# A change to a kernel

A Trainium2 kernel in raw Bass. Each change is traced through the code before it is run; then its result is given, and at the end why.

## The inputs

From the reference program:

~~~python
kernel_name = 'mk_flamingo_gated_d4_seqx_r4_1f1cdb'
~~~

The reference program's inputs, by name, type and shape:

~~~text
x: float32 [1, 2048, 256]
ctx_1024: float32 [1, 1601, 256]
mask_BxS2_if0: int32 [1, 1601]
mask_BxSxS2_bf0: bool [1, 2048, 1601]
mask_BxS2_bf0: bool [1, 1601]
g_xattn: float32 [4]
g_ffn: float32 [4]
L0_xattn_Wk: float32 [256, 256]
L0_xattn_bk: float32 [256]
L0_xattn_Wv: float32 [256, 256]
L0_xattn_bv: float32 [256]
L0_xattn_Wq: float32 [256, 256]
L0_xattn_bq: float32 [256]
L0_xattn_Woff: float32 [80, 256]
L0_xattn_boff: float32 [80]
L0_xattn_Wo: float32 [256, 256]
L0_xattn_bo: float32 [256]
L0_ffn_w1: float32 [1024, 256]
L0_ffn_conv_w: float32 [1024, 1, 3]
L0_ffn_conv_b: float32 [1024]
L0_ffn_w2: float32 [256, 1024]
L1_xattn_Wq: float32 [256, 256]
L1_xattn_bq: float32 [256]
L1_xattn_Wk: float32 [256, 256]
L1_xattn_bk: float32 [256]
L1_xattn_Wv: float32 [256, 256]
L1_xattn_bv: float32 [256]
L1_xattn_Wo: float32 [256, 256]
L1_xattn_bo: float32 [256]
L1_ffn_w_gate: float32 [1024, 256]
L1_ffn_w_up: float32 [1024, 256]
L1_ffn_w_down: float32 [256, 1024]
L2_xattn_Wq: float32 [256, 256]
L2_xattn_Wk: float32 [256, 256]
L2_xattn_Wv: float32 [256, 256]
L2_xattn_Wo: float32 [256, 256]
L2_ffn_shared_w1: float32 [1024, 256]
L2_ffn_shared_b1: float32 [1024]
L2_ffn_shared_w2: float32 [256, 1024]
L2_ffn_shared_b2: float32 [256]
L2_ffn_router_w: float32 [8, 256]
L2_ffn_router_b: float32 [8]
L2_ffn_spec_w1: float32 [8, 1024, 256]
L2_ffn_spec_b1: float32 [8, 1024]
L2_ffn_spec_w2: float32 [8, 256, 1024]
L2_ffn_spec_b2: float32 [8, 256]
L3_xattn_Wq: float32 [256, 256]
L3_xattn_Wkv: float32 [256, 512]
L3_xattn_Wout: float32 [256, 256]
L3_xattn_bout: float32 [256]
L3_ffn_router_w: float32 [8, 256]
L3_ffn_w1: float32 [8, 1024, 256]
L3_ffn_b1: float32 [8, 1024]
L3_ffn_w2: float32 [8, 256, 1024]
L3_ffn_b2: float32 [8, 256]
~~~

## The kernel

This version passes the check below. Parts that the changes do not touch are left out, as marked.

~~~python
P = 128
S = 2048
D = 256
DC = D // P
NT = S // P
CH = 512
NCH = S // CH
H = 16
HD = D // H
M = 1601
MT = (M + P - 1) // P
MPAD = MT * P
MW = MPAD // 4
NK = 5
NO = H * NK
# ... lines 16 to 21 stand in the diff
MASKED = -float(2 ** 30)
LOWEST = -3.0e38
# ... lines 24 to 26 left out
def make_env(nc, dram, keep):
    from concourse import mybir
    env = Env()
    env.nc, env.dram = nc, dram
    env.f32, env.bf16, env.fp8 = mybir.dt.float32, mybir.dt.bfloat16, mybir.dt.float8e4
    env.i32, env.u32, env.u8 = mybir.dt.int32, mybir.dt.uint32, mybir.dt.uint8
    env.ACT, env.ALU, env.AX = mybir.ActivationFunctionType, mybir.AluOpType, mybir.AxisListType
    f32, bf16 = env.f32, env.bf16
    def sb(name, shape, dt=f32):
        return keep.enter_context(nc.sbuf_tensor(name, shape, dt))
    env.X = sb("X", [P, NT, D])
    env.Y = sb("Y", [P, NT, D])
    env.YT = sb("YT", [P, DC, S])
    env.stats = sb("stats", [P, NT, 6])
    env.moments = sb("moments", [P, NT, 2])
    env.spread = sb("spread", [P, NT])
    env.rstd = sb("rstd", [P, NT])
    env.identity = sb("identity", [P, P])
    env.identity_b = sb("identity_b", [P, P], bf16)
    env.ones = sb("ones", [P, P])
    env.above_kq = sb("above_kq", [P, P], bf16)
    env.above_qk = sb("above_qk", [P, P], bf16)
    env.mask_diag = sb("mask_diag", [P, P], bf16)
    env.gates = sb("gates", [P, 8])
    env.tern = {"w1": sb("t_w1", [P, DC, F], bf16), "w2": sb("t_w2", [P, FT, D], bf16),
                "gate": sb("t_gate", [P, DC, F], bf16), "up": sb("t_up", [P, DC, F], bf16),
                "down": sb("t_down", [P, FT, D], bf16)}
    env.tern_scale = sb("tern_scale", [P, 8])
# ... lines 55 to 68 stand in the diff
    def dram_scratch(name, shape, dt=f32):
        return nc.dram_tensor(name, shape, dt, kind="Internal").ap()
    env.table = dram_scratch("kv_table", [MPAD * H, 4 * HD])
    env.q_parts = dram_scratch("q_parts", [H, PARTS, S], bf16)
    env.k_parts = [None] + [dram_scratch(f"k_parts{n}", [H, PARTS, w], bf16)
                            for n, w in ((1, MPAD), (2, MPAD), (3, M + S))]
# ... lines 75 to 80 stand in the diff
    u, v = env.ln_uses, env.ln_turns
    env.ln_uses += 1
    env.ln_turns += turned
    def vector(dve):
        with dve.Fori(0, NT, 1) as t:
            dve.bn_stats(env.stats[:, t, :], X[:, t, :]).then_inc(ln["stats"], 1)
        dve.wait_ge(ln["stats"], 2 * NT * u + NT)
        for t in range(NT):
            dve.bn_aggr(env.moments[:, t, :], env.stats[:, t, :]).then_inc(ln["stats"], 1)
# ... lines 90 to 119 left out
def bass_ds(start, size):
    import concourse.bass as bass
    return bass.ds(start, size)
def stage_prep(env, keep, scratch):
    ALU, ACT, dram = env.ALU, env.ACT, env.dram
    x_in, g_in, g_ready = env.sem("x_in"), env.sem("gates_in"), env.sem("gates_ready")
    zeroed, drawn = env.sem("const_zeroed"), env.sem("const_drawn")
    def sync(sp):
        sp.dma_start(env.X[:, :, :], dram["x"].rearrange("(t p) d -> p t d", p=P)).then_inc(x_in, 16)
        sp.dma_start(env.gates[:, 0:4], dram["g_xattn"].partition_broadcast(P)).then_inc(g_in, 16)
        sp.dma_start(env.gates[:, 4:8], dram["g_ffn"].partition_broadcast(P)).then_inc(g_in, 16)
        sp.wait_ge(x_in, 16)
    def gpsimd(pool):
# ... lines 133 to 139 left out
        pool.affine_select(env.mask_diag[:, :], env.mask_diag[:, :], [[-1, P]], ALU.not_equal, MASKED,
                           base=0, channel_multiplier=1).then_inc(drawn, 1)
        pool.affine_select(env.above_kq[:, :], env.above_kq[:, :], [[1, P]], ALU.is_ge, 1.0,
                           base=0, channel_multiplier=-1).then_inc(drawn, 1)
        pool.affine_select(env.above_qk[:, :], env.above_qk[:, :], [[-1, P]], ALU.is_ge, 1.0,
                           base=0, channel_multiplier=1).then_inc(drawn, 1)
        pool.wait_ge(drawn, 4)
        pool.tensor_copy(env.identity_b[:, :], env.identity[:, :]).then_inc(drawn, 1)
    def scalar(act):
# ... lines 149 to 154 stand in the diff
        sp.dma_start(env.dram["out"].rearrange("(t p) d -> p t d", p=P), env.X[:, :, :]).then_inc(stored, 16)
        sp.wait_ge(stored, 16)
    return {"sp": sync}
def stage_quant(env, keep, scratch):
    nc, ALU, ACT, f32 = env.nc, env.ALU, env.ACT, env.f32
    names = ("w1", "w2", "gate", "up", "down")
    cols = DC * F
# ... lines 162 to 166 left out
    summed, total, scale, coarse = (env.sem(n) for n in ("abs_summed", "abs_total", "w_scale", "w_rounded"))
    def sync(sp):
        for n, name in enumerate(names):
            if n >= 2:
                sp.wait_ge(coarse, 3 * (n - 1))
            sp.dma_start(raw[n % 2][:, :].rearrange("p (c f) -> p c f", c=(DC if name not in ("w2", "down") else FT)),
                         env.dram["t_" + name].rearrange("(c p) f -> p c f", p=P)).then_inc(loaded[n % 2], 16)
# ... lines 174 to 198 left out
    return {"sp": sync, "act": scalar, "pe": tensor, "dve": vector}
# ... lines 200 to 207 left out
    base = [DC * 4 * n for n in range(len(jobs))]
# ... lines 209 to 215 left out
        def body(job, half, chunk, k, u):
            weight, source, first, width = job[0:4]
            pe.wait_ge(whole_ready, u + 1)
            for c in range(DC):
                last = pe.matmul(env.PS[:, k, 0:width], weight[:, c, P * half:P * (half + 1)],
                                 source[:, c, bass_ds(chunk * width + first, width)], start=(c == 0), stop=(c == DC - 1))
            last.then_inc(projected, 1)
# ... lines 223 to 238 left out
        def body(job, half, chunk, k, u):
            w = job[3]
            dve.wait_ge(first_part, u + 1)
            dve.tensor_tensor(rest[:, 0:w], whole[k][:, 0:w], parts[k][:, 0, 0:w], ALU.subtract).then_inc(inner, 1)
            dve.wait_ge(inner, u * 2 + 1)
            dve.tensor_copy(parts[k][:, 1, 0:w], rest[:, 0:w]).then_inc(inner, 1)
            dve.wait_ge(inner, u * 2 + 2)
            dve.tensor_tensor(parts[k][:, 2, 0:w], rest[:, 0:w], parts[k][:, 1, 0:w], ALU.subtract).then_inc(split, 1)
            dve.wait_ge(split, u + 1)
# ... lines 248 to 274 left out
    env.CT = keep.enter_context(env.nc.sbuf_tensor("CT", [P, DC, MPAD + 4], env.f32))
# ... lines 276 to 278 left out
    def sync(sp):
        sp.wait_ge(zeroed, 1)
        for c in range(DC):
            sp.dma_start(env.CT[:, c, 2:2 + M], env.dram["ctxT"][P * c:P * (c + 1), :]).then_inc(loaded, 16)
        sp.wait_ge(loaded, 16 * DC)
    return {"dve": vector, "sp": sync}
def stage_kv(env, keep, scratch):
    nc, ACT, dram = env.nc, env.ACT, env.dram
# ... lines 287 to 292 left out
    w_in = [env.sem(f"kv_w_in{n}") for n in layers]
# ... lines 294 to 333 left out
    return {"sp": sync, "pe": tensor, "act": scalar, "dve": split["dve"]}
# ... lines 335 to 338 left out
def stage_attention(env, keep, scratch, n):
    from contextlib import ExitStack
    nc, ACT, ALU, AX, f32, bf16, dram, PS = env.nc, env.ACT, env.ALU, env.AX, env.f32, env.bf16, env.dram, env.PS
    own = n == 3
# ... lines 343 to 345 left out
    EXP_BANKS, PROB_SLOTS, MAX_SLOTS = 3, 8, 2
    MAX_COLS = 2 * CH
# ... lines 348 to 354 stand in the diff
    exp_units, exp_steps = [], []
    order = [(hh, t) for hh in range(2) for t in range(KT)]
# ... lines 357 to 382 left out
    NE_, NM_, NS_ = len(exp_units), len(max_units), len(order)
# ... lines 384 to 388 left out
    total = sum(cost(s) for s in exp_steps)
    both, at, k = [], 0.0, 0
# ... lines 391 to 402 left out
    first = ExitStack()
# ... lines 404 to 422 left out
    w_in, qb_ready, self_v, self_out = sem("w_in"), sem("qb_ready"), sem("self_v"), sem("self_out")
# ... lines 424 to 433 left out
    ln = layer_norm(env)
    gate = env.gates[:, n:n + 1]
# ... lines 436 to 694 left out
    hidden, union = sb("hidden", [P, NT]), sb("union", [P, M], env.bf16)
    loaded, ready, inner, key_in = sem("mask_loaded"), sem("mask_ready"), sem("mask_inner"), sem("mask_key_in")
    ALU, AX, dram = env.ALU, env.AX, env.dram
# ... lines 698 to 737 left out
    nc, ALU, AX = env.nc, env.ALU, env.AX
    words = S * M // 4 // P
    env.any_masked = keep.enter_context(nc.sbuf_tensor("any_masked", [1, 1], env.i32))
# ... lines 741 to 744 left out
    loaded, found, total, flag = (env.sem(f"flag_{x}") for x in ("loaded", "found", "total", "made"))
    def sync(sp):
        sp.dma_start(raw[:, :], env.dram["mask_words"].rearrange("(p w) -> p w", p=P)).then_inc(loaded, 16)
        sp.dma_start(raw_k[:, :], env.dram["mask_k"].unsqueeze(0)).then_inc(loaded, 16)
# ... lines 749 to 761 left out
    return {"sp": sync, "dve": vector, "pe": tensor}
def stage_sample_points(env, keep, scratch):
    nc, ACT, ALU, AX, f32, dram, PS = env.nc, env.ACT, env.ALU, env.AX, env.f32, env.dram, env.PS
    ALL = NT * NO
    def sb(name, shape, dt=f32, where=scratch):
        return where.enter_context(nc.sbuf_tensor(f"p_{name}", shape, dt))
    env.Q0 = sb("queries", [P, NT, D], where=keep)
    env.frac = sb("frac", [P, NT, NO], where=keep)
    env.rows = sb("rows", [P, NT + 1, NO], env.i32, where=keep)
# ... lines 771 to 780 left out
    w_in, valid_made, iota_made = env.sem("p_w_in"), env.sem("p_valid_made"), env.sem("p_iota_made")
# ... lines 782 to 784 left out
    chain = env.sem("p_chain")
    ln = layer_norm(env)
    LOADS = 9
    LINKS = 33
    env.rows_made = (chain, LINKS)
    def sync(sp):
        sp.dma_start(wkv[:, :, :], dram["wkv0"].rearrange("(c p) e -> p c e", p=P)).then_inc(w_in, 16)
        sp.dma_start(bkv_row[:, :], dram["bkv0"].unsqueeze(0)).then_inc(w_in, 16)
        sp.dma_start(wq[:, :, :], dram["wq0"].rearrange("(c p) e -> p c e", p=P)).then_inc(w_in, 16)
        sp.dma_start(bq_col[:, :], dram["bq0_col"]).then_inc(w_in, 16)
        sp.dma_start(bq_row[:, :], dram["bq0"].unsqueeze(0)).then_inc(w_in, 16)
        sp.dma_start(woff[:, :, :], dram["woff0"].rearrange("(c p) e -> p c e", p=P)).then_inc(w_in, 16)
        sp.dma_start(boff[:, :], dram["boff0"].partition_broadcast(P)).then_inc(w_in, 16)
        sp.dma_start(mask_i[:, :], dram["mask_len"].partition_broadcast(P)).then_inc(w_in, 32)
# ... lines 799 to 804 left out
    def gpsimd(pool):
        pool.memset(valid[:, :], 0.0).then_inc(valid_made, 1)
        pool.wait_ge(valid_made, 1)
        pool.memset(valid[:, 2:2 + M], 1.0).then_inc(valid_made, 1)
        pool.iota(pos[:, :].rearrange("p (t h k) -> p t h k", t=NT, h=H), [[P, NT], [0, H], [1, NK]],
                  base=-(NK + 1) // 2, channel_multiplier=1, allow_small_or_imprecise_dtypes=True).then_inc(iota_made, 1)
        pool.iota(head_no[:, :].rearrange("p (t h k) -> p t h k", t=NT, h=H), [[0, NT], [1, H], [0, NK]],
                  base=0, channel_multiplier=0, allow_small_or_imprecise_dtypes=True).then_inc(iota_made, 1)
# ... lines 813 to 873 left out
        def link(ins):
            count[0] += 1
            ins.then_inc(chain, 1)
            dve.wait_ge(chain, count[0])
# ... lines 878 to 917 left out
def stage_sample(env, keep, scratch):
    import concourse.bass as bass
    nc, ACT, ALU, AX, f32, dram, PS = env.nc, env.ACT, env.ALU, env.AX, env.f32, env.dram, env.PS
    def sb(name, shape, dt=f32):
        return scratch.enter_context(nc.sbuf_tensor(f"s_{name}", shape, dt))
# ... lines 923 to 925 left out
    got = [sb(f"got{k}", [P, NO, 4 * HD]) for k in range(2)]
    prod = sb("prod", [P, NO, HD])
    score, weight = sb("score", [P, NO]), sb("weight", [P, NO])
    best, total = sb("best", [P, H]), sb("total", [P, H])
    ctx, ctxT = [sb(f"ctx{k}", [P, D]) for k in range(2)], [sb(f"ctxT{k}", [P, DC, P]) for k in range(2)]
    w_in, b_ready, rows_copied, got_free = (env.sem(f"s_{x}") for x in ("w_in", "b_ready", "rows_copied", "got_free"))
    gathered = [env.sem(f"s_gathered{k}") for k in range(2)]
    chain, shifted, expd, ctx_ready, turned, turned_out, out_mm = (
        env.sem(f"s_{x}") for x in ("chain", "shifted", "expd", "ctx_ready", "turned", "turned_out", "out_mm"))
    def sync(sp):
        sp.dma_start(wo[:, :, :], dram["wo0"].rearrange("(c p) e -> p c e", p=P)).then_inc(w_in, 16)
        sp.dma_start(bo[:, :], dram["bo0"].partition_broadcast(P)).then_inc(w_in, 16)
    def gpsimd(pool):
        pool.sem_inc(got_free, 2)
        pool.wait_ge(*env.rows_made)
        pool.tensor_copy(rows_now[0][:, :], env.rows[:, 0, :]).then_inc(rows_copied, 1)
        with pool.Fori(0, NT // AHEAD, 1) as it:
            for k in range(AHEAD):
                tile = it * AHEAD + k
                pool.wait_ge(got_free, tile + 1)
                pool.wait_ge(rows_copied, tile + 1)
                pool.tensor_copy(rows_now[(k + 1) % AHEAD][:, :],
                                 env.rows[:, bass_ds(tile + 1, 1), :].rearrange("p o n -> p (o n)")).then_inc(rows_copied, 1)
                for j in range(NO):
                    pool.indirect_dma_start(out=got[k % 2][:, j, :], out_offset=None, in_=env.table,
                                            in_offset=bass.IndirectOffsetOnAxis(ap=rows_now[k][:, j:j + 1].bitcast(env.u32), axis=0),
                                            bounds_check=MPAD * H - 1, oob_is_err=False).then_inc(gathered[k % 2], 16)
    LINKS = 11
# ... lines 954 to 962 left out
                def link(ins):
                    count[0] += 1
                    ins.then_inc(chain, 1)
                    dve.wait_ge(chain, tile * LINKS + count[0])
# ... lines 967 to 1019 left out
    nc, ACT, ALU, AX, PS = env.nc, env.ACT, env.ALU, env.AX, env.PS
    ln = layer_norm(env, turned=False)
    Y, X = env.Y, env.X
    amax, scale, unit = sb("amax", [P, NT]), sb("scale", [P, NT]), sb("unit", [P, NT])
# ... lines 1024 to 1026 left out
    step, rounded, turned, ready = sem("q_step"), sem("q_rounded"), sem("q_turned"), sem("q_ready")
# ... lines 1028 to 1065 left out
    nc, ACT, ALU, AX, f32, bf16, dram, PS = env.nc, env.ACT, env.ALU, env.AX, env.f32, env.bf16, env.dram, env.PS
    def sb(name, shape, dt=f32, where=None):
        return (where or scratch).enter_context(nc.sbuf_tensor(f"c_{name}", shape, dt))
    def sem(name):
        return env.sem(f"c_{name}")
    from contextlib import ExitStack
    hidden = sb("hidden", [P, FT, S])
# ... lines 1073 to 1102 left out
    def sync(sp):
        sp.dma_start(taps[:, :, :], dram["conv_w"]).then_inc(par_in, 16)
        sp.dma_start(conv_b[:, :], dram["conv_b"]).then_inc(par_in, 16)
# ... lines 1106 to 1145 left out
        dve.tensor_scalar(worth[:, :], quant["unit"][:, :], env.tern_scale[:, 0:1], None, ALU.mult).then_inc(edges, 1)
# ... lines 1147 to 1200 left out
def stage_gated_ffn(env, keep, scratch):
    nc, ACT, ALU, AX, f32, bf16, PS = env.nc, env.ACT, env.ALU, env.AX, env.f32, env.bf16, env.PS
    def sb(name, shape, dt=f32):
        return scratch.enter_context(nc.sbuf_tensor(f"g_{name}", shape, dt))
    def sem(name):
        return env.sem(f"g_{name}")
# ... lines 1207 to 1210 left out
    hid = [sb(f"hid{k}", [P, F]) for k in range(2)]
# ... lines 1212 to 1214 left out
    consts, gate_mm, up_mm, relu_done, chain, hid_done, rounded, turned, turned_out, down_mm = (
        sem(x) for x in ("consts", "gate_mm", "up_mm", "relu_done", "chain", "hid_done", "rounded", "turned", "turned_out", "down_mm"))
    gate_bank = PS[:, 0:2, :].rearrange("p b c -> p (b c)")
    up_bank = PS[:, 2:4, :].rearrange("p b c -> p (b c)")
    LINKS = 6
# ... lines 1220 to 1222 left out
        def both(tile):
            for bank, name, free, signal in ((gate_bank, "gate", relu_done, gate_mm), (up_bank, "up", hid_done, up_mm)):
                pe.wait_ge(free, tile + 1)
                for b in range(2):
                    for c in range(DC):
                        last = pe.matmul(bank[:, CH * b:CH * (b + 1)], quant["ints"][:, c, bass_ds(tile * P, P)],
                                         env.tern[name][:, c, CH * b:CH * (b + 1)], start=(c == 0), stop=(c == DC - 1))
                last.then_inc(signal, 1)
# ... lines 1231 to 1257 left out
        def turn(tile, k):
            act.wait_ge(turned, tile + 1)
            act.activation(intsT[k][:, :, :], PS[:, 4 + k, :].bitcast(bf16).rearrange("p (f t) -> p f t", f=FT), ACT.Copy).then_inc(turned_out, 1)
# ... lines 1261 to 1272 left out
    def vector(dve):
        quant["vector"](dve)
        dve.wait_ge(quant["step"], 5)
        dve.tensor_scalar(g_worth[:, :], quant["unit"][:, :], env.tern_scale[:, 2:3], None, ALU.mult).then_inc(consts, 1)
        dve.tensor_scalar(u_worth[:, :], quant["unit"][:, :], env.tern_scale[:, 3:4], None, ALU.mult).then_inc(consts, 1)
# ... lines 1278 to 1282 left out
            def link(ins):
                count[0] += 1
                ins.then_inc(chain, 1)
                dve.wait_ge(chain, tile * LINKS + count[0])
# ... lines 1287 to 1309 left out
        hidden(NT - 1, 1)
        add(NT - 2, 0)
# ... lines 1312 to 1362 stand in the diff
        pe.wait_ge(*ln["yt"])
        for t in range(NT):
            for c in range(DC):
# ... lines 1366 to 1414 stand in the diff
        act.activation(prob[:, :, :], logit[:, :, :], ACT.Exp).then_inc(expd, 1)
        for g in range(NCH):
# ... lines 1417 to 1451 stand in the diff
        link(dve.tensor_reduce(total[:, :], prob[:, :, :], AX.X, ALU.add))
        link(dve.reciprocal(total[:, :], total[:, :]))
# ... lines 1454 to 1470 stand in the diff
            link(dve.tensor_scalar(total[:, :], total[:, :], 1e-8, None, ALU.add))
        link(dve.reciprocal(total[:, :], total[:, :]))
# ... lines 1473 to 1516 stand in the diff
                    eng.drain().then_inc(env.done[name], 1)
                for e in ENGINES:
                    entered[e] += e not in skip
                if name not in skip:
                    for e in ENGINES:
# ... lines 1522 to 1528 stand in the diff
            run("pe", pe)
        @block.scalar
        def _(act):
            run("act", act)
        @block.vector
        def _(dve):
# ... lines 1535 to 1539 left out
        def _(sp):
            run("sp", sp)
def ALL_STAGES(env, place, keep):
    from contextlib import ExitStack
    place(stage_prep)
    place(stage_mask_flag)
# ... lines 1546 to 1552 stand in the diff
    place(stage_attention, 2)
    place(stage_expert_ffn, 2)
    place(stage_attention, 3)
    place(stage_expert_ffn, 3)
    place(stage_store)
def layout(i):
# ... lines 1559 to 1567 stand in the diff
        return np.ascontiguousarray(a.reshape(a.shape[:-3] + (2 * D,)))
# ... lines 1569 to 1576 stand in the diff
        "x": a["x"][0], "ctxT": np.ascontiguousarray(a["ctx_1024"][0].T),
        "g_xattn": a["g_xattn"], "g_ffn": a["g_ffn"],
# ... lines 1579 to 1585 left out
        "wq1": t("L1_xattn_Wq"), "bq1": columns(a["L1_xattn_bq"]), "wk1": t("L1_xattn_Wk"), "bk1": columns(a["L1_xattn_bk"]),
        "wv1": t("L1_xattn_Wv"), "bv1": a["L1_xattn_bv"], "wo1": t("L1_xattn_Wo"), "bo1": a["L1_xattn_bo"],
# ... lines 1588 to 1601 stand in the diff
    import concourse.bacc as bacc
# ... lines 1603 to 1605 left out
    arrays, dram = {}, {}
    for name, a in layout(inputs).items():
        arrays["in_" + name] = a
        dram[name] = nc.dram_tensor("in_" + name, a.shape, mybir.dt.from_np(a.dtype), kind="ExternalInput").ap()
    dram["out"] = nc.dram_tensor("out_x", (S, D), mybir.dt.float32, kind="ExternalOutput").ap()
# ... lines 1611 to 1613 left out
~~~

## The check

Each version is built for the chip and then run in the instruction-level simulator with its race detector on. The run must end, and the outputs must be finite and agree with the reference within bounds. A version can fail by a data race, a semaphore race, a deadlock, NaN or inf, wrong values, a read of memory that it has not written, or a refusal by the build. The simulator fills memory that was never written with NaN and refuses most reads of bytes that still belong to an earlier tile.

## Change 1, to the kernel above

~~~diff
--- before.py
+++ after.py
@@ -16,6 +16,9 @@
 F = 1024
 FT = F // P
 E = 8
+SLOT = 256
+SLOTS = 2 * S // SLOT + E - 1
+W_ROW = DC * F + FT * D + FT
 PARTS = 6 * HD
 EPS = 1e-5
 ROUND = 12582912.0
@@ -55,14 +58,10 @@
     env.PS = keep.enter_context(nc.psum_tensor("PS", [P, 8, CH], f32))
     def sem(name):
         return keep.enter_context(nc.semaphore(name))
-    def shared_sem(name):
-        if name not in env.shared:
-            env.shared[name] = sem(name)
-        if name not in env.to_clear:
-            env.to_clear.append(name)
-        return env.shared[name]
-    env.sem, env.shared_sem = sem, shared_sem
-    env.shared, env.to_clear = {}, []
+    def stage_sem(name):
+        env.stage_sems.append(nc.alloc_semaphore(name=name))
+        return env.stage_sems[-1]
+    env.sem, env.stage_sems = stage_sem, []
     env.done = {e: sem(f"stage_done_{e}") for e in ENGINES}
     env.ln = {n: sem(f"ln_{n}") for n in ("stats", "var", "root", "rstd", "y", "transposed", "yt")}
     env.ln_uses = env.ln_turns = 0
@@ -75,6 +74,8 @@
     env.v_rows = [None] + [dram_scratch(f"v_rows{n}", [P, MT, D]) for n in (1, 2, 3)]
     env.neg_max = dram_scratch("neg_max", [H, S], bf16)
     env.heads_out = dram_scratch("heads_out", [2, D, S])
+    env.slots_in = dram_scratch("slots_in", [SLOTS * SLOT, D])
+    env.slots_out = dram_scratch("slots_out", [SLOTS * SLOT, D])
     return env
 def layer_norm(env, turned=True):
     X, Y, YT, ALU, ln = env.X, env.Y, env.YT, env.ALU, env.ln
@@ -149,6 +150,15 @@
         act.wait_ge(g_in, 32)
         act.activation(env.gates[:, :], env.gates[:, :], ACT.Tanh).then_inc(g_ready, 1)
     return {"sp": sync, "pool": gpsimd, "act": scalar}
+def stage_fill(env, keep, scratch):
+    filled = env.sem("slots_filled")
+    starts = range(0, SLOTS * SLOT, S)
+    def sync(sp):
+        for first in starts:
+            rows = min(S, SLOTS * SLOT - first)
+            sp.dma_start(env.slots_in[first:first + rows, :], env.dram["x"][0:rows, :]).then_inc(filled, 16)
+        sp.wait_ge(filled, 16 * len(starts))
+    return {"sp": sync}
 def stage_store(env, keep, scratch):
     stored = env.sem("x_stored")
     def sync(sp):
@@ -348,7 +358,7 @@
     def sb(name, shape, dt=f32, where=scratch):
         return where.enter_context(nc.sbuf_tensor(f"a{n}_{name}", shape, dt))
     def sem(name):
-        return env.shared_sem(f"attention_{name}")
+        return env.sem(f"a{n}_{name}")
     tiles = [(P * t, min(P, M - P * t), P * t if causal else 0, causal) for t in range(MT)]
     if own:
         tiles += [(M + P * t, P, P * t, True) for t in range(NT)]
@@ -1312,51 +1322,85 @@
         add(NT - 1, 1)
     return {"pe": tensor, "act": scalar, "dve": vector}
 def stage_expert_ffn(env, keep, scratch, n):
+    import concourse.bass as bass
     nc, ACT, ALU, AX, f32, dram, PS = env.nc, env.ACT, env.ALU, env.AX, env.f32, env.dram, env.PS
     shared = 1 if n == 2 else 0
     EX = E + shared
     def sb(name, shape, dt=f32):
         return scratch.enter_context(nc.sbuf_tensor(f"e{n}_{name}", shape, dt))
     def sem(name):
-        return env.shared_sem(f"experts_{name}")
-    w1 = [sb(f"w1_{k}", [P, DC, F]) for k in range(2)]
-    w2 = [sb(f"w2_{k}", [P, FT, D]) for k in range(2)]
-    b1 = [sb(f"b1_{k}", [P, FT]) for k in range(2)]
+        return env.sem(f"e{n}_{name}")
+    w = [sb(f"w{k}", [P, W_ROW]) for k in range(2)]
+    w1 = [t[:, 0:DC * F].rearrange("p (c f) -> p c f", c=DC) for t in w]
+    w2 = [t[:, DC * F:DC * F + FT * D].rearrange("p (f d) -> p f d", f=FT) for t in w]
+    b1 = [t[:, DC * F + FT * D:W_ROW] for t in w]
     b2 = sb("b2", [EX, D])
     router, router_b = sb("router", [P, DC, E]), sb("router_b", [P, E])
-    hid = [sb(f"hid{k}", [P, FT, CH]) for k in range(2)]
+    hid = [sb(f"hid{k}", [P, FT, CH if shared else SLOT]) for k in range(2)]
+    rows_in = [sb(f"rows_in{k}", [P, SLOT // P, D]) for k in range(2)]
+    slotT = [sb(f"slotT{k}", [P, DC, SLOT]) for k in range(2)]
+    rows_out = [sb(f"rows_out{k}", [P, SLOT // P, D]) for k in range(2)]
+    FETCH = 4
+    got = [sb(f"got{k}", [P, 2, D]) for k in range(FETCH)]
     logit, prob, rank, cmp_ = (sb(x, [P, NT, E]) for x in ("logit", "prob", "rank", "cmp"))
     best, total = sb("best", [P, NT]), sb("total", [P, NT])
     weight = sb("weight", [P, NT, EX])
     weightT = sb("weightT", [EX, S])
+    chosen = sb("chosen", [P, NT, E], env.bf16)
+    ones_b = sb("ones_b", [P, P], env.bf16)
+    before = sb("before", [P, NT + 1, E])
+    first_slot = sb("first_slot", [P, E + 1])
+    need, need_fix, need_i = sb("need", [P, E]), sb("need_fix", [P, E]), sb("need_i", [P, E], env.i32)
+    place, mine = sb("place", [P, NT, E]), [sb(f"mine{k}", [P, NT, E]) for k in range(2)]
+    place_f, place_i, part = sb("place_f", [P, 2, NT]), sb("place_i", [P, NT, 2], env.i32), sb("part", [P, NT, 2])
+    slot_no, past = sb("slot_no", [P, SLOTS]), sb("past", [P, SLOTS, E])
+    owner, owner_row = sb("owner", [P, SLOTS]), sb("owner_row", [P, SLOTS], env.i32)
     ln = layer_norm(env)
     par_in, chain, shifted, expd, logit_mm, weight_ready, turned, turned_out, bias_mm, x_bias = (
         sem(x) for x in ("par_in", "chain", "shifted", "expd", "logit_mm", "weight_ready", "turned", "turned_out", "bias_mm", "x_bias"))
-    w_in = [sem(f"w_in{k}") for k in range(2)]
-    hid_mm, hid_out, out_mm, out_done = (sem(x) for x in ("hid_mm", "hid_out", "out_mm", "out_done"))
+    chosen_ready, prefix_mm, placed, scattered, iota_made = (sem(x) for x in ("chosen_ready", "prefix_mm", "placed", "scattered", "iota_made"))
+    shared_in, hid_mm, hid_out, shared_mm, shared_done = (sem(x) for x in ("shared_in", "hid_mm", "hid_out", "shared_mm", "shared_done"))
+    rows_turned, slot_turned, slot_out, out_copied = (sem(x) for x in ("rows_turned", "slot_turned", "slot_out", "out_copied"))
+    w_in, x_in, out_stored = ([sem(f"{x}{k}") for k in range(2)] for x in ("w_in", "x_in", "out_stored"))
+    fetched, mixed = [sem(f"fetched{k}") for k in range(FETCH)], sem("mixed")
     gate = env.gates[:, 4 + n:5 + n]
     LOADS = 3 if shared else 2
-    UNITS = NCH * FT
-    def w_in_wait(e, k):
-        return (w_in[k], e * 24 + (48 if k == 0 else 24))
+    SHARED_HID = NCH * FT * shared
+    def both(eng, body, start, end):
+        with eng.Fori(start // 2, end // 2, 1) as it:
+            for k in range(2):
+                body(it * 2 + k, k, it)
+        if end % 2:
+            body(end - 1, 0, end // 2)
     def sync(sp):
         sp.dma_start(router[:, :, :], dram[f"router{n}"].rearrange("(c p) e -> p c e", p=P)).then_inc(par_in, 16)
         if shared:
             sp.dma_start(router_b[:, :], dram["router_b2"].partition_broadcast(P)).then_inc(par_in, 16)
+            sp.dma_start(w[1][:, :], dram["ew_2"][0:P, :]).then_inc(shared_in, 16)
         sp.dma_start(b2[:, :], dram[f"eb2_{n}"]).then_inc(par_in, 16)
-        def load(e, k, free):
-            if free is not None:
-                sp.wait_ge(out_mm, free)
-            sp.dma_start(b1[k][:, :], dram[f"eb1_{n}"][bass_ds(e * P, P), :]).then_inc(w_in[k], 16)
-            sp.dma_start(w1[k][:, :, :], dram[f"ew1_{n}"][bass_ds(e * D, D), :].rearrange("(c p) f -> p c f", p=P)).then_inc(w_in[k], 16)
-            sp.dma_start(w2[k][:, :, :], dram[f"ew2_{n}"][bass_ds(e * F, F), :].rearrange("(f p) d -> p f d", p=P)).then_inc(w_in[k], 16)
-        load(0, 0, None)
-        load(1, 1, None)
-        with sp.Fori(1, E // 2, 1) as it:
-            load(it * 2, 0, (it * 2 - 1) * NT + 8)
-            load(it * 2 + 1, 1, it * 2 * NT + 8)
+        sp.wait_ge(placed, 2)
+        sp.wait_ge(scattered, 2 * NT * 16)
+        def load(s, k, it):
+            row = sp.value_load(owner_row[0:1, bass_ds(s, 1)], min_val=0, max_val=(EX - 1) * P)
+            sp.wait_ge(slot_out, s + 1)
+            sp.dma_start(rows_in[k][:, :, :], env.slots_in[bass_ds(s * SLOT, SLOT), :].rearrange("(j p) d -> p j d", p=P)).then_inc(x_in[k], 16)
+            sp.dma_start(w[k][:, :], dram[f"ew_{n}"][bass_ds(row, P), :]).then_inc(w_in[k], 16)
+        def store(s, k):
+            sp.wait_ge(out_copied, s + 3)
+            sp.dma_start(env.slots_out[bass_ds(s * SLOT, SLOT), :].rearrange("(j p) d -> p j d", p=P),
+                         rows_out[k][:, :, :]).then_inc(out_stored[k], 16)
+        def step(s, k, it):
+            load(s, k, it)
+            store(s - 2, k)
+        load(0, 0, 0)
         if shared:
-            load(E, 0, (E - 1) * NT + 8)
+            sp.wait_ge(shared_mm, NT)
+        load(1, 1, 0)
+        both(sp, step, 2, SLOTS)
+        for s in (SLOTS - 2, SLOTS - 1):
+            store(s, s % 2)
+        for k in range(2):
+            sp.wait_ge(out_stored[k], 16 + 16 * ((SLOTS + 1 - k) // 2))
     def tensor(pe):
         ln["tensor"](pe)
         pe.wait_ge(par_in, 16 * LOADS)
@@ -1366,49 +1410,75 @@
                 last = pe.matmul(PS[:, 4, E * t:E * (t + 1)], env.YT[:, c, P * t:P * (t + 1)], router[:, c, :],
                                  start=(c == 0), stop=(c == DC - 1))
         last.then_inc(logit_mm, 1)
-        def hidden(e, k, chunk, unit, cols):
-            if chunk == 0:
-                pe.wait_ge(*w_in_wait(e, k))
+        pe.wait_ge(chosen_ready, 2)
+        flat = chosen[:, :, :].rearrange("p t e -> p (t e)")
+        pe.matmul(PS[:, 5, 0:NT * E], env.above_qk[:, :], flat, start=True, stop=True)
+        pe.matmul(PS[:, 6, 0:NT * E], ones_b[:, :], flat, start=True, stop=True).then_inc(prefix_mm, 1)
+        pe.wait_ge(weight_ready, 1)
+        for g in range(NCH):
+            for j in range(4):
+                last = pe.transpose(PS[0:EX, g, P * j:P * (j + 1)], weight[:, 4 * g + j, :], env.identity[:, :])
+            last.then_inc(turned, 1)
+        pe.wait_ge(placed, 1)
+        for t in range(NT):
+            pe.wait_ge(turned_out, t // 4 + 1)
+            if t >= 4:
+                pe.wait_ge(x_bias, t - 3)
+            pe.matmul(PS[:, 4 + t % 4, 0:D], weightT[:, P * t:P * (t + 1)], b2[:, :], start=True, stop=True).then_inc(bias_mm, 1)
+        pe.wait_ge(x_bias, NT)
+        if shared:
+            pe.wait_ge(shared_in, 16)
+            for chunk in range(NCH):
+                for f in range(FT):
+                    pe.wait_ge(hid_out, FT * chunk + f + 1)
+                    for c in range(DC):
+                        last = pe.matmul(PS[:, f % 4, :], w1[1][:, c, P * f:P * (f + 1)], env.YT[:, c, CH * chunk:CH * (chunk + 1)],
+                                         start=(c == 0), stop=(c == DC - 1))
+                    last.then_inc(hid_mm, 1)
+                for f in range(FT):
+                    pe.wait_ge(hid_out, FT * chunk + f + 5)
+                    for j in range(4):
+                        if f == 0 and chunk >= 1:
+                            pe.wait_ge(shared_done, 4 * (chunk - 1) + j + 1)
+                        last = pe.matmul(PS[:, 4 + j, 0:D], hid[chunk % 2][:, f, P * j:P * (j + 1)], w2[1][:, f, :],
+                                         start=(f == 0), stop=(f == FT - 1))
+                        if f == FT - 1:
+                            last.then_inc(shared_mm, 1)
+            pe.wait_ge(shared_done, NT)
+        def turn(s, k, it):
+            pe.wait_ge(x_in[k], it * 16 + 16)
+            pe.wait_ge(slot_turned, s + 1)
+            for c in range(DC):
+                for j in range(SLOT // P):
+                    last = pe.transpose(PS[:, 6 + k, SLOT * c + P * j:SLOT * c + P * (j + 1)],
+                                        rows_in[k][:, j, P * c:P * (c + 1)], env.identity[:, :])
+            last.then_inc(rows_turned, 1)
+        def hidden(s, k, it):
+            pe.wait_ge(w_in[k], it * 16 + 16)
+            pe.wait_ge(slot_turned, s + 3)
             for f in range(FT):
-                pe.wait_ge(hid_out, unit + (f + 1))
+                pe.wait_ge(hid_out, s * FT + (SHARED_HID + f + 1))
                 for c in range(DC):
-                    last = pe.matmul(PS[:, f % 4, :], w1[k][:, c, P * f:P * (f + 1)], env.YT[:, c, cols],
+                    last = pe.matmul(PS[:, f % 4, 0:SLOT], w1[k][:, c, P * f:P * (f + 1)], slotT[k][:, c, :],
                                      start=(c == 0), stop=(c == DC - 1))
                 last.then_inc(hid_mm, 1)
-        def output(e, k, chunk, unit, tiles_before):
-            for f in range(FT):
-                pe.wait_ge(hid_out, unit + (f + 5))
-                for j in range(4):
-                    if f == 0:
-                        pe.wait_ge(out_done, tiles_before + (j + 1))
-                    last = pe.matmul(PS[:, 4 + j, 0:D], hid[chunk % 2][:, f, P * j:P * (j + 1)], w2[k][:, f, :],
+        def output(s, k):
+            pe.wait_ge(out_copied, s + 1)
+            for j in range(SLOT // P):
+                for f in range(FT):
+                    if j == 0:
+                        pe.wait_ge(hid_out, s * FT + (SHARED_HID + f + 5))
+                    last = pe.matmul(PS[:, 4 + k, D * j:D * (j + 1)], hid[k][:, f, P * j:P * (j + 1)], w2[k][:, f, :],
                                      start=(f == 0), stop=(f == FT - 1))
-                    if f == FT - 1:
-                        last.then_inc(out_mm, 1)
-        def bias():
-            for g in range(NCH):
-                if g == 0:
-                    pe.wait_ge(weight_ready, 1)
-                for j in range(4):
-                    last = pe.transpose(PS[0:EX, g, P * j:P * (j + 1)], weight[:, 4 * g + j, :], env.identity[:, :])
-                last.then_inc(turned, 1)
-            for t in range(NT):
-                pe.wait_ge(turned_out, t // 4 + 1)
-                if t >= 4:
-                    pe.wait_ge(x_bias, t - 3)
-                pe.matmul(PS[:, 4 + t % 4, 0:D], weightT[:, P * t:P * (t + 1)], b2[:, :], start=True, stop=True).then_inc(bias_mm, 1)
-            pe.wait_ge(x_bias, NT)
-        bias()
-        def expert(e, k):
-            for chunk in range(NCH):
-                unit = e * UNITS + chunk * FT
-                hidden(e, k, chunk, unit, slice(CH * chunk, CH * (chunk + 1)))
-                output(e, k, chunk, unit, e * NT + 4 * chunk)
-        with pe.Fori(0, E // 2, 1) as it:
-            for k in range(2):
-                expert(it * 2 + k, k)
-        if shared:
-            expert(E, 0)
+            last.then_inc(slot_out, 1)
+        def step(s, k, it):
+            hidden(s, k, it)
+            turn(s + 1, 1 - k, it + k)
+            output(s, k)
+        turn(0, 0, 0)
+        both(pe, step, 0, SLOTS - 1)
+        hidden(SLOTS - 1, (SLOTS - 1) % 2, (SLOTS - 1) // 2)
+        output(SLOTS - 1, (SLOTS - 1) % 2)
     def scalar(act):
         ln["scalar"](act)
         act.wait_ge(shifted, 1)
@@ -1417,35 +1487,38 @@
             act.wait_ge(turned, g + 1)
             act.activation(weightT[:, CH * g:CH * (g + 1)], PS[0:EX, g, :], ACT.Copy).then_inc(turned_out, 1)
         act.sem_inc(hid_out, 4)
-        def expert(e, k):
-            act.wait_ge(*w_in_wait(e, k))
+        if shared:
+            act.wait_ge(shared_in, 16)
             for chunk in range(NCH):
                 for f in range(FT):
-                    act.wait_ge(hid_mm, e * UNITS + (chunk * FT + f + 1))
-                    if f == 0:
-                        act.wait_ge(out_mm, e * NT + (4 * chunk - 4 + 8))
-                    act.activation(hid[chunk % 2][:, f, :], PS[:, f % 4, :], ACT.Gelu_apprx_tanh,
-                                   bias=b1[k][:, f:f + 1]).then_inc(hid_out, 1)
-        with act.Fori(0, E // 2, 1) as it:
-            for k in range(2):
-                expert(it * 2 + k, k)
-        if shared:
-            expert(E, 0)
+                    if f == 0 and chunk >= 2:
+                        act.wait_ge(shared_mm, 4 * (chunk - 1))
+                    act.wait_ge(hid_mm, FT * chunk + f + 1)
+                    act.activation(hid[chunk % 2][:, f, :], PS[:, f % 4, :], ACT.Gelu_apprx_tanh, bias=b1[1][:, f:f + 1]).then_inc(hid_out, 1)
+            act.wait_ge(shared_mm, NT)
+        def step(s, k, it):
+            act.wait_ge(w_in[k], it * 16 + 16)
+            act.wait_ge(slot_out, s + 1)
+            for f in range(FT):
+                act.wait_ge(hid_mm, s * FT + (SHARED_HID + f + 1))
+                act.activation(hid[k][:, f, 0:SLOT], PS[:, f % 4, 0:SLOT], ACT.Gelu_apprx_tanh, bias=b1[k][:, f:f + 1]).then_inc(hid_out, 1)
+        both(act, step, 0, SLOTS)
     def vector(dve):
         count = [0]
         def link(ins):
             count[0] += 1
             ins.then_inc(chain, 1)
             dve.wait_ge(chain, count[0])
+        dve.memset(ones_b[:, :], 1.0).then_inc(chosen_ready, 1)
         ln["vector"](dve)
         dve.wait_ge(logit_mm, 1)
         three = [P, NT, E]
-        got = PS[:, 4, 0:NT * E].rearrange("p (t e) -> p t e", t=NT)
+        logits = PS[:, 4, 0:NT * E].rearrange("p (t e) -> p t e", t=NT)
         if shared:
             dve.wait_ge(par_in, 16 * LOADS)
-            link(dve.tensor_tensor(logit[:, :, :], got, router_b[:, :].unsqueeze(1).to_broadcast(three), ALU.add))
+            link(dve.tensor_tensor(logit[:, :, :], logits, router_b[:, :].unsqueeze(1).to_broadcast(three), ALU.add))
         else:
-            link(dve.tensor_copy(logit[:, :, :], got))
+            link(dve.tensor_copy(logit[:, :, :], logits))
         link(dve.tensor_reduce(best[:, :], logit[:, :, :], AX.X, ALU.max))
         dve.tensor_tensor(logit[:, :, :], logit[:, :, :], best[:, :].unsqueeze(2).to_broadcast(three), ALU.subtract).then_inc(shifted, 1)
         dve.wait_ge(expd, 1)
@@ -1454,17 +1527,15 @@
         link(dve.tensor_tensor(prob[:, :, :], prob[:, :, :], total[:, :].unsqueeze(2).to_broadcast(three), ALU.mult))
         link(dve.memset(rank[:, :, :], 0.0))
         for e in range(E):
-            mine = prob[:, :, e:e + 1]
-            for lo, hi, op in ((0, e, ALU.is_gt), (e, E, ALU.is_ge)):
-                if e == 0 and lo == hi:
-                    continue
-                if lo == e:
-                    lo += 1
-                if lo >= hi:
-                    continue
-                w = [P, NT, hi - lo]
-                link(dve.tensor_tensor(cmp_[:, :, lo:hi], mine.to_broadcast(w), prob[:, :, lo:hi], op))
-                link(dve.tensor_tensor(rank[:, :, lo:hi], rank[:, :, lo:hi], cmp_[:, :, lo:hi], ALU.add))
+            own = prob[:, :, e:e + 1]
+            for lo, hi, op in ((0, e, ALU.is_gt), (e + 1, E, ALU.is_ge)):
+                if lo < hi:
+                    wide = [P, NT, hi - lo]
+                    link(dve.tensor_tensor(cmp_[:, :, lo:hi], own.to_broadcast(wide), prob[:, :, lo:hi], op))
+                    link(dve.tensor_tensor(rank[:, :, lo:hi], rank[:, :, lo:hi], cmp_[:, :, lo:hi], ALU.add))
+        dve.tensor_scalar(chosen[:, :, :], rank[:, :, :], 2.0, None, ALU.is_lt).then_inc(chosen_ready, 1)
+        for k in range(2):
+            link(dve.tensor_scalar(mine[k][:, :, :], rank[:, :, :], float(k), None, ALU.is_equal))
         link(dve.scalar_tensor_tensor(prob[:, :, :], rank[:, :, :], 2.0, prob[:, :, :], ALU.is_lt, ALU.mult))
         link(dve.tensor_reduce(total[:, :], prob[:, :, :], AX.X, ALU.add))
         if not shared:
@@ -1473,44 +1544,112 @@
         link(dve.tensor_scalar(total[:, :], total[:, :], gate, None, ALU.mult))
         if shared:
             link(dve.tensor_copy(weight[:, :, 0:1], gate.unsqueeze(1).to_broadcast([P, NT, 1])))
-        dve.tensor_tensor(weight[:, :, shared:EX], prob[:, :, :], total[:, :].unsqueeze(2).to_broadcast(three), ALU.mult).then_inc(weight_ready, 1)
+        weights = weight[:, :, shared:EX]
+        dve.tensor_tensor(weights, prob[:, :, :], total[:, :].unsqueeze(2).to_broadcast(three), ALU.mult).then_inc(weight_ready, 1)
+        dve.wait_ge(weight_ready, 1)
+        dve.wait_ge(prefix_mm, 1)
+        in_tile, of_tile = (PS[:, b, 0:NT * E].rearrange("p (t e) -> p t e", t=NT) for b in (5, 6))
+        link(dve.memset(before[:, 0, :], 0.0))
+        for t in range(NT):
+            link(dve.tensor_tensor(before[:, t + 1, :], of_tile[:, t, :], before[:, t, :], ALU.add))
+        link(dve.tensor_scalar(need[:, :], before[:, NT, :], 1.0 / SLOT, (SLOT - 1) / SLOT, ALU.mult, ALU.add))
+        link(dve.tensor_copy(need_i[:, :], need[:, :]))
+        link(dve.tensor_copy(need_fix[:, :], need_i[:, :]))
+        link(dve.tensor_tensor(need[:, :], need_fix[:, :], need[:, :], ALU.is_gt))
+        link(dve.tensor_tensor(need[:, :], need_fix[:, :], need[:, :], ALU.subtract))
+        link(dve.memset(first_slot[:, 0:1], 0.0))
+        for e in range(E):
+            link(dve.tensor_tensor(first_slot[:, e + 1:e + 2], first_slot[:, e:e + 1], need[:, e:e + 1], ALU.add))
+        link(dve.tensor_tensor(place[:, :, :], in_tile, before[:, 0:NT, :], ALU.add))
+        link(dve.scalar_tensor_tensor(place[:, :, :], first_slot[:, 0:E].unsqueeze(1).to_broadcast(three), float(SLOT),
+                                      place[:, :, :], ALU.mult, ALU.add))
+        for k in range(2):
+            link(dve.tensor_tensor(cmp_[:, :, :], mine[k][:, :, :], place[:, :, :], ALU.mult))
+            link(dve.tensor_reduce(place_f[:, k, :], cmp_[:, :, :], AX.X, ALU.add))
+            link(dve.tensor_tensor(cmp_[:, :, :], mine[k][:, :, :], weights, ALU.mult))
+            link(dve.tensor_reduce(part[:, :, k], cmp_[:, :, :], AX.X, ALU.add))
+        dve.tensor_copy(place_i[:, :, :].rearrange("p t k -> p k t"), place_f[:, :, :]).then_inc(placed, 1)
+        dve.wait_ge(iota_made, 1)
+        wide = [P, SLOTS, E]
+        link(dve.tensor_tensor(past[:, :, :], slot_no[:, :].unsqueeze(2).to_broadcast(wide),
+                               first_slot[:, 1:E + 1].unsqueeze(1).to_broadcast(wide), ALU.is_ge))
+        link(dve.tensor_reduce(owner[:, :], past[:, :, :], AX.X, ALU.add))
+        link(dve.tensor_scalar(owner[:, :], owner[:, :], float(E - 1), float(shared), ALU.min, ALU.add))
+        dve.tensor_scalar(owner_row[:, :], owner[:, :], float(P), None, ALU.mult).then_inc(placed, 1)
         for t in range(NT):
             dve.wait_ge(bias_mm, t + 1)
             dve.tensor_tensor(env.X[:, t, :], PS[:, 4 + t % 4, 0:D], env.X[:, t, :], ALU.add).then_inc(x_bias, 1)
         dve.wait_ge(x_bias, NT)
-        dve.sem_inc(out_done, 4)
-        def expert(e):
+        if shared:
             for t in range(NT):
-                dve.wait_ge(out_mm, e * NT + (t + 1 + 8))
-                if t == 0:
-                    dve.wait_ge(out_done, e * NT + 4)
-                dve.scalar_tensor_tensor(env.X[:, t, :], PS[:, 4 + t % 4, 0:D],
-                                         weight[:, t, bass_ds(e, 1)], env.X[:, t, :], ALU.mult, ALU.add).then_inc(out_done, 1)
-        with dve.Fori(0, E // 2, 1) as it:
+                dve.wait_ge(shared_mm, t + 1)
+                dve.scalar_tensor_tensor(env.X[:, t, :], PS[:, 4 + t % 4, 0:D], gate, env.X[:, t, :], ALU.mult, ALU.add).then_inc(shared_done, 1)
+            dve.wait_ge(shared_done, NT)
+        for s in (slot_turned, out_copied, slot_out):
+            dve.sem_inc(s, 2)
+        for k in range(2):
+            dve.sem_inc(out_stored[k], 16)
+        def enter(s, k):
+            dve.wait_ge(rows_turned, s + 1)
+            dve.wait_ge(slot_out, s + 1)
+            dve.tensor_copy(slotT[k][:, :, :].rearrange("p c t -> p (c t)"), PS[:, 6 + k, :]).then_inc(slot_turned, 1)
+        def leave(s, k, it):
+            dve.wait_ge(slot_out, s + 3)
+            dve.wait_ge(out_stored[k], it * 16 + 16)
+            dve.tensor_copy(rows_out[k][:, :, :].rearrange("p j d -> p (j d)"), PS[:, 4 + k, :]).then_inc(out_copied, 1)
+        def step(s, k, it):
+            enter(s + 1, 1 - k)
+            leave(s, k, it)
+        enter(0, 0)
+        both(dve, step, 0, SLOTS - 1)
+        leave(SLOTS - 1, (SLOTS - 1) % 2, (SLOTS - 1) // 2)
+        for t in range(NT):
+            dve.wait_ge(fetched[t % FETCH], 32 * (t // FETCH + 1))
+            dve.scalar_tensor_tensor(env.X[:, t, :], got[t % FETCH][:, 0, :], part[:, t, 0:1], env.X[:, t, :], ALU.mult, ALU.add).then_inc(mixed, 1)
+            dve.wait_ge(mixed, 2 * t + 1)
+            dve.scalar_tensor_tensor(env.X[:, t, :], got[t % FETCH][:, 1, :], part[:, t, 1:2], env.X[:, t, :], ALU.mult, ALU.add).then_inc(mixed, 1)
+    def gpsimd(pool):
+        pool.iota(slot_no[:, :], [[1, SLOTS]], base=0, channel_multiplier=0, allow_small_or_imprecise_dtypes=True).then_inc(iota_made, 1)
+        pool.wait_ge(*ln["y"])
+        pool.wait_ge(placed, 1)
+        for t in range(NT):
             for k in range(2):
-                expert(it * 2 + k)
-        if shared:
-            expert(E)
-    def gpsimd(pool):
-        pool.sem_inc(out_mm, 8)
+                pool.indirect_dma_start(out=env.slots_in, in_=env.Y[:, t, :], in_offset=None,
+                                        out_offset=bass.IndirectOffsetOnAxis(ap=place_i[:, t, k:k + 1].bitcast(env.u32), axis=0),
+                                        bounds_check=SLOTS * SLOT - 1, oob_is_err=False).then_inc(scattered, 16)
+        for k in range(2):
+            pool.wait_ge(out_stored[k], 16 + 16 * ((SLOTS + 1 - k) // 2))
+        for t in range(NT):
+            if t >= FETCH:
+                pool.wait_ge(mixed, 2 * (t - FETCH) + 2)
+            for k in range(2):
+                pool.indirect_dma_start(out=got[t % FETCH][:, k, :], out_offset=None, in_=env.slots_out,
+                                        in_offset=bass.IndirectOffsetOnAxis(ap=place_i[:, t, k:k + 1].bitcast(env.u32), axis=0),
+                                        bounds_check=SLOTS * SLOT - 1, oob_is_err=False).then_inc(fetched[t % FETCH], 16)
     return {"pe": tensor, "act": scalar, "dve": vector, "sp": sync, "pool": gpsimd}
 def build(nc, dram):
     from contextlib import ExitStack
     stages = []
+    held = []
     with ExitStack() as keep:
         env = make_env(nc, dram, keep)
         def place(make, *args, hold=None, skip=(), beside=()):
-            with ExitStack() as scratch:
+            with ExitStack() as scratch, ExitStack() as aside:
                 made = make(env, hold or keep, scratch, *args)
                 for other in beside:
-                    place(other, skip=skip)
-                stages.append((made, () if beside else skip, [env.shared[s] for s in env.to_clear]))
-                env.to_clear.clear()
+                    stages.append((other(env, None, aside.enter_context(ExitStack())), skip, ()))
+                    aside.close()
+                held.append(list(env.stage_sems))
+                env.stage_sems.clear()
+                stages.append((made, (), held[-1]))
+            if len(held) >= 2:
+                for s in held[-2]:
+                    nc.release_semaphore(s)
         ALL_STAGES(env, place, keep)
         block = keep.enter_context(nc.Block())
         def run(name, eng):
             entered = {e: 0 for e in ENGINES}
-            for made, skip, shared in stages:
+            for made, skip, to_clear in stages:
                 if name not in skip:
                     if name in made:
                         made[name](eng)
@@ -1522,7 +1661,7 @@
                         if e != name and e not in skip:
                             eng.wait_ge(env.done[e], entered[e])
                 if name == "pool":
-                    for s in shared:
+                    for s in to_clear:
                         eng.sem_clear(s)
         @block.tensor
         def _(pe):
@@ -1546,7 +1685,7 @@
     with ExitStack() as front:
         place(stage_ctx, hold=front)
         place(stage_sample_points, hold=front)
-        place(stage_sample, beside=(stage_kv, stage_quant), skip=("pool",))
+        place(stage_sample, beside=(stage_kv, stage_quant, stage_fill), skip=("pool",))
     place(stage_conv_ffn)
     place(stage_attention, 1)
     place(stage_gated_ffn)
@@ -1559,9 +1698,6 @@
     import numpy as np
     def t(name):
         return np.ascontiguousarray(np.asarray(i[name]).T)
-    def experts(a):
-        a = np.asarray(a)
-        return np.ascontiguousarray(a.transpose(0, 2, 1)).reshape(-1, a.shape[1])
     def heads(k, v):
         k, v = (a.reshape(a.shape[:-1] + (H, 1, HD)) for a in (k, v))
         a = np.concatenate([k, v], axis=-2)
@@ -1569,8 +1705,11 @@
     def columns(a):
         a = np.asarray(a).reshape(a.shape[:-1] + (-1, P))
         return np.moveaxis(a, -1, 0)
-    def expert_columns(a):
-        return np.moveaxis(columns(a), 0, 1).reshape(-1, FT)
+    def expert_rows(w1, w2, b1):
+        n = len(w1)
+        first = w1.transpose(0, 2, 1).reshape(n, DC, P, F).transpose(0, 2, 1, 3).reshape(n * P, DC * F)
+        second = w2.transpose(0, 2, 1).reshape(n, FT, P, D).transpose(0, 2, 1, 3).reshape(n * P, FT * D)
+        return np.concatenate([first, second, b1.reshape(n, FT, P).transpose(0, 2, 1).reshape(n * P, FT)], axis=1)
     a = {k: np.asarray(v) for k, v in i.items()}
     mask = np.ascontiguousarray(a["mask_BxSxS2_bf0"][0])
     out = {
@@ -1588,14 +1727,12 @@
         "t_gate": t("L1_ffn_w_gate"), "t_up": t("L1_ffn_w_up"), "t_down": t("L1_ffn_w_down"),
         "wq2": t("L2_xattn_Wq"), "wk2": t("L2_xattn_Wk"), "wv2": t("L2_xattn_Wv"), "wo2": t("L2_xattn_Wo"),
         "router2": t("L2_ffn_router_w"), "router_b2": a["L2_ffn_router_b"],
-        "ew1_2": np.concatenate([t("L2_ffn_shared_w1"), experts(a["L2_ffn_spec_w1"])]),
-        "ew2_2": np.concatenate([t("L2_ffn_shared_w2"), experts(a["L2_ffn_spec_w2"])]),
-        "eb1_2": expert_columns(np.concatenate([a["L2_ffn_shared_b1"][None], a["L2_ffn_spec_b1"]])),
+        "ew_2": np.concatenate([expert_rows(a["L2_ffn_shared_w1"][None], a["L2_ffn_shared_w2"][None], a["L2_ffn_shared_b1"][None]),
+                                expert_rows(a["L2_ffn_spec_w1"], a["L2_ffn_spec_w2"], a["L2_ffn_spec_b1"])]),
         "eb2_2": np.concatenate([a["L2_ffn_shared_b2"][None], a["L2_ffn_spec_b2"]]),
         "wq3": a["L3_xattn_Wq"], "wk3": a["L3_xattn_Wkv"][:, :D], "wv3": a["L3_xattn_Wkv"][:, D:],
         "wo3": a["L3_xattn_Wout"], "bo3": a["L3_xattn_bout"],
-        "router3": t("L3_ffn_router_w"), "ew1_3": experts(a["L3_ffn_w1"]), "ew2_3": experts(a["L3_ffn_w2"]),
-        "eb1_3": expert_columns(a["L3_ffn_b1"]), "eb2_3": a["L3_ffn_b2"],
+        "router3": t("L3_ffn_router_w"), "ew_3": expert_rows(a["L3_ffn_w1"], a["L3_ffn_w2"], a["L3_ffn_b1"]), "eb2_3": a["L3_ffn_b2"],
     }
     return {k: np.ascontiguousarray(v) for k, v in out.items()}
 def kernel(**inputs):
~~~

### Trace

1. The hunks in order.
- Constants: SLOT = 256, SLOTS = 2*2048/256 + 7 = 23, W_ROW = 2048 + 2048 + 8 = 4104.
- make_env: `shared_sem` goes. `env.sem` becomes `stage_sem`, which allocates a semaphore and appends it to `env.stage_sems`.
- New DRAM scratch `slots_in` and `slots_out`, each [5888, 256].
- `stage_fill` copies x into `slots_in`.
- Attention and expert semaphores now come from `env.sem`.
- Expert stage: tokens are scattered to slots, each slot runs one expert, and the results are gathered back. It touches banks 0-7, `w`, `rows_in`, `slotT`, `rows_out`, `got` and many semaphores.
- `place`/`run`: every stage's `env.sem` semaphores are kept in `held`, cleared by Pool after that stage, and released one stage later. `stage_fill` joins the beside list.
- layout: `ew_2` and `ew_3` hold packed rows.

2. `stage_fill`. The starts are 0, 2048 and 4096, with 2048, 2048 and 1792 rows, which covers all 5888. SP waits for 48, and each DMA gives 16. Unused slot rows therefore hold finite x rather than NaN. The destinations are disjoint.

3. Slot arithmetic. `above_qk` gets 1.0 where p - i < 0, so the matmul counts tokens p < i; its initial memset is among lines left out. `need` is count/256 + 255/256, and the is_gt correction floors it whichever way the cast rounds. The sum of ceilings is at most floor((4096 + 8*255)/256) = 23, which fits. `owner` is capped at E-1 and shifted by `shared`, so `owner_row` stays at or below (EX-1)*128. Indices are in bounds.

4. PSUM in the routing. Logits lie in bank 4, prefixes in 5 and 6, transposes in 0-3. The bias matmuls into 4-7 follow `pe.wait_ge(placed, 1)`, which DVE signals after its reads of 4, 5 and 6. Each DVE sum takes one PSUM tensor, as the Trainium skill's PSUM page requires. In `output` the j = 1 start clears the bank's bits after j = 0 is complete, so no sum is lost.

5. The slot pipeline. Can slot 2 overwrite `w[0]` too early? `load(2)` waits `slot_out` >= 3, which is the initial 2 plus output(0), and ACT's bias reads were needed by output(0). Closed. For s = 10, it = 5, k = 0: `hidden` waits `w_in[0]` >= 96, exactly loads 0, 2, 4, 6, 8, 10; `leave` waits `out_stored[0]` >= 96, the seed plus five stores. Last, s = 22: `both(pe, step, 0, 22)` ends at 21 with `turn(22, 0, 11)`, then hidden and output of 22 are explicit. The final `out_stored` is 16 + 12*16 = 208 for k = 0 and 16 + 11*16 = 192 for k = 1, which are the values awaited. One load per half is in flight, so a count cannot be filled by a later DMA.

6. The shared expert at n = 2. `w[1]` arrives on `shared_in`; `load(1)` waits `shared_mm` >= 16. ACT waits `shared_mm` >= 4 before chunk 2 overwrites `hid[0]`. Bank 4+j waits `shared_done`. These close.

7. Scatter and gather. SP waits `scattered` >= 512 = 32 DMAs of 16, the full count. Pool gathers after both `out_stored` totals and reuses `got` after `mixed`. Scatter rows are distinct, since each pair has its own place.

8. Reuse of semaphores. A stage's set is released after the next stage is made, so it can return two stages later. Pool clears before its done increment of the following stage, and the other engines await that increment. A physical alias is therefore ordered.

9. Now the clears by owner: does any later stage wait on an earlier stage's semaphore? `stage_sample_points` has `chain = env.sem("p_chain")`, `LINKS = 33` and `env.rows_made = (chain, LINKS)`. `stage_sample`'s Pool stream has `pool.sem_inc(got_free, 2)` and then `pool.wait_ge(*env.rows_made)`. This is a wait across a stage boundary.

10. The old code there: `env.sem` was the plain `sem`, and the clear list held only names made by `shared_sem`, which were attention and experts. `p_chain` stayed at 33, so the wait passed.

11. The new code: `p_chain` is in `env.stage_sems` when `make` returns inside `place(stage_sample_points, hold=front)`, so it enters `held[-1]` and the tuple `(made, (), held[-1])`. That stage has an empty skip, so Pool runs its part, drains, and waits `eng.wait_ge(env.done[e], entered[e])` for the other engines. By then DVE has raised the chain to 33 and drained. Pool then reaches `for s in to_clear: eng.sem_clear(s)`, and `p_chain` becomes 0.

12. Could Pool reach the wait before the clear? Both sit in Pool's one instruction stream, clear first. The entries between, for kv, quant and fill, skip Pool and have an empty clear list. So Pool meets `p_chain` >= 33 with the value 0.

13. Could another increment lift it? The printed increments are DVE's `ins.then_inc(chain, 1)` in `stage_sample_points`, all finished before the barrier. `stage_sample`'s own `chain` is a different semaphore, allocated while `p_chain` is still held: `held[-2]` is released only after `stage_sample` and its beside stages are made. A later stage that receives the same physical semaphore cannot start until Pool's done increment for `stage_sample`. Nothing reaches 33. Pool never issues a gather and the other engines stop at `gathered`.

14. Is the clear itself a semaphore race? It follows the barrier of all engines, and the later wait is on the same engine. It is ordered, so the result is a plain hang.

15. Other cross-stage uses: the layer-norm and done semaphores come from `sem` under `keep` and are not cleared. `hold` becomes None for kv and quant; any remaining uses of `keep` would be in lines left out, and the printed lines show none.

16. Forecast: the new slot pipeline balances in its counts. The generalised clear, however, zeroes `p_chain` before Pool's `wait_ge(*env.rows_made)` on every schedule, well before the expert stages are reached. The run should stop there, with Pool waiting for ever.

Verdict before the run: it deadlocks (chance of passing: 4 in 100).

### Result

The version deadlocked.

~~~text
DeadlockException: Deadlock detected!
simulate(): machine quiescent with 21 timeline(s) still parked — deadlock:
  The program has branches, so an instruction said to be still to come may never run.
  Core 0: PL is stuck at I-18122 (TensorCopy, kernel.py:951): p_chain (Sem135) is 0 and must be >= 33. Everything found on this core that adds to it has run; DVE I-13739 (TensorTensor, kernel.py:925) is the last in program order.
  Core 0: SP is stuck at I-20586 (EventSemaphore, just before kernel.py:1114): stage_d
~~~

## Trying a fix

Steps 9 to 13 found this fault. The message's p_chain (Sem135), 0 where PL must see >= 33, is LINKS after `eng.sem_clear(s)`. A repair must drop this stale wait; Pool's `env.done` waits already follow DVE's drain. SP's line is cut at `stage_d`.

~~~diff
--- before.py
+++ after.py
@@ -948,5 +948,4 @@
     def gpsimd(pool):
         pool.sem_inc(got_free, 2)
-        pool.wait_ge(*env.rows_made)
         pool.tensor_copy(rows_now[0][:, :], env.rows[:, 0, :]).then_inc(rows_copied, 1)
         with pool.Fori(0, NT // AHEAD, 1) as it:
~~~

Pool leaves `stage_sample_points` only after DVE has drained and raised its done count, so `env.rows` is complete before the first `tensor_copy`, and nothing printed waits on a cleared semaphore any more. `p_chain` stays in the clear list, so its reuse starts at 0. The risk lies behind the hang: the slot pipeline has not run yet, and a left-out line may hold another wait across stages. The printed counts balance, which favours passing. Chance of passing: 77 in 100.

The patched version stopped with an error in the simulator.

~~~text
RuntimeError: Attempt to update semaphore #140 e2_chosen_ready but it's being used by a software dma
~~~

### A second try, on top of the first

The first cause held: Pool passes the old wait, and a second fault that the hang hid now shows. Number 140 was likely `s_gathered0`: counting on from `p_chain` at Sem135, `w_in`, `b_ready`, `rows_copied`, `got_free` and `gathered0` take 136 to 140. Pool's `indirect_dma_start` uses it, and such a DMA is a software one. `nc.release_semaphore(s)` later hands the number to `e2_chosen_ready`, which DVE raises at its `memset` of `ones_b`; the simulator refuses that. Clearing the value does not end the DMA's claim. A repair can keep semaphores of Pool's DMAs out of the recycled set. `scattered` and `fetched` carry the same slip, since the set of n = 2 is free again for n = 3, so all three take semaphores held by `keep`, one per use, hence needing no clear.

~~~diff
--- before.py
+++ after.py
@@ -62,5 +62,5 @@
         env.stage_sems.append(nc.alloc_semaphore(name=name))
         return env.stage_sems[-1]
-    env.sem, env.stage_sems = stage_sem, []
+    env.sem, env.stage_sems, env.kept_sem = stage_sem, [], sem
     env.done = {e: sem(f"stage_done_{e}") for e in ENGINES}
     env.ln = {n: sem(f"ln_{n}") for n in ("stats", "var", "root", "rstd", "y", "transposed", "yt")}
@@ -940,5 +940,5 @@
     ctx, ctxT = [sb(f"ctx{k}", [P, D]) for k in range(2)], [sb(f"ctxT{k}", [P, DC, P]) for k in range(2)]
     w_in, b_ready, rows_copied, got_free = (env.sem(f"s_{x}") for x in ("w_in", "b_ready", "rows_copied", "got_free"))
-    gathered = [env.sem(f"s_gathered{k}") for k in range(2)]
+    gathered = [env.kept_sem(f"s_gathered{k}") for k in range(2)]
     chain, shifted, expd, ctx_ready, turned, turned_out, out_mm = (
         env.sem(f"s_{x}") for x in ("chain", "shifted", "expd", "ctx_ready", "turned", "turned_out", "out_mm"))
@@ -1358,9 +1358,10 @@
     par_in, chain, shifted, expd, logit_mm, weight_ready, turned, turned_out, bias_mm, x_bias = (
         sem(x) for x in ("par_in", "chain", "shifted", "expd", "logit_mm", "weight_ready", "turned", "turned_out", "bias_mm", "x_bias"))
-    chosen_ready, prefix_mm, placed, scattered, iota_made = (sem(x) for x in ("chosen_ready", "prefix_mm", "placed", "scattered", "iota_made"))
+    chosen_ready, prefix_mm, placed, iota_made = (sem(x) for x in ("chosen_ready", "prefix_mm", "placed", "iota_made"))
+    scattered = env.kept_sem(f"e{n}_scattered")
     shared_in, hid_mm, hid_out, shared_mm, shared_done = (sem(x) for x in ("shared_in", "hid_mm", "hid_out", "shared_mm", "shared_done"))
     rows_turned, slot_turned, slot_out, out_copied = (sem(x) for x in ("rows_turned", "slot_turned", "slot_out", "out_copied"))
     w_in, x_in, out_stored = ([sem(f"{x}{k}") for k in range(2)] for x in ("w_in", "x_in", "out_stored"))
-    fetched, mixed = [sem(f"fetched{k}") for k in range(FETCH)], sem("mixed")
+    fetched, mixed = [env.kept_sem(f"e{n}_fetched{k}") for k in range(FETCH)], sem("mixed")
     gate = env.gates[:, 4 + n:5 + n]
     LOADS = 3 if shared else 2
~~~

No printed software-DMA semaphore returns to the free set, so no compute engine can inherit one. Each starts at 0 and serves one stage, so 512 for `scattered` and 128 for each `fetched` stay right. Twelve semaphores now live to the end, two during the early stages, which should fit. Left-out Pool DMAs could hold the same slip, and the slot pipeline has still not run, though its printed counts balance. Chance of passing: 77 in 100.

The patched version passed the check.

The passing run confirms that the stage barrier is order enough without the wait and that no refusal remains; it was not run on a chip. The patches cure both faults. The first try's "must" is too strict: making `p_chain` with the plain `sem`, out of the clear list, should also let the wait pass, as it did before the change; that was not run. The passing run does not prove the reading of 140 as `s_gathered0`, a guess across left-out lines, nor the `scattered` and `fetched` hunks, which were not tested alone. Given up are the clear and recycling of twelve semaphores. `env.rows_made = (chain, LINKS)` has no printed reader now and can go if no left-out line reads it.

## Why change 1 failed

The rule that decides the hang comes from the code and the message: a wait cannot pass after its semaphore is cleared with no increment left. Before the change only names made by `shared_sem` were cleared, which protected this wait. A chip would likely hang in the same way (not run), since the clear and the wait are in the program itself.

The hang hid a second fault. Clearing a semaphore that a software DMA has used is not enough to hand it to a compute engine afterwards. This rule comes from the simulator's refusal; the Trainium skill's page "DMA: Bandwidth & Descriptors" likewise asks for a dedicated semaphore for DMA, at 0 at its first DMA use. Before the change the plain `sem` held `gathered` to the end, and the expert stages issued no Pool DMA. What a chip does with such a reuse is not shown here.

The trace in hindsight. The forecast of the deadlock was right, and steps 9 to 13 decided it. One detail at the end of step 13 is false: not all the other engines stop at `gathered`, since the message shows SP parked at a semaphore whose name begins `stage_d`, which is a stage barrier's wait. The hang does not depend on it.

Step 8 settles the order of a reuse but does not ask what kind of user the semaphore had, so it misses the second fault. The recounts hold: 23 slots, 48 for the fill, 96 at slot 10, totals 208 and 192, and 512 for `scattered`. The deadlocked run stopped before the expert stages; the patched version ran through them and passed, which agrees with steps 3 to 7. Step 3 rested partly on the left-out memset of `above_qk`, and step 15 on left-out lines that might use `keep`.

To carry over. When a change widens which semaphores are cleared and recycled at a stage's end, search for every wait in a later stage on a semaphore that an earlier stage made, such as one passed through an environment attribute, and let no semaphore that a Pool DMA has used pass to a compute engine after a clear alone; keeping it out of the recycled set is one way.
